# A change to a kernel

A Trainium2 kernel in raw Bass. Each change is traced through the code before it is run; then its result is given, and at the end why.

## The inputs

From the reference program:

~~~python
kernel_name = 'mk_conv_preact_d1_conv_nhwc32_d18857'
_drawn_inputs = setup_inputs
def setup_inputs(seed: int = 0):
    np.random.seed(seed)
    _w = jnp.asarray
    def _rec_inputs():
        import jax
        import jax.numpy as jnp
        _gk = jax.random.key(seed)
        x = 7.22e-05 + 1 * jax.random.normal(jax.random.fold_in(_gk, 1), (32, 256, 32, 32), jnp.float32)
        return x
    x = _rec_inputs()
    def _L0_conv_setup():
        import jax, jax.numpy as jnp
        import numpy as np
        B, C, W, H = (32, 256, 32, 32)
        key = jax.random.key(seed)
        ks = jax.random.split(key, 9)
        s = 1.0 / np.sqrt(C)
        return {'x': jax.random.normal(ks[0], (B, C, W, H), dtype=jnp.float32), 'Wq': jax.random.normal(ks[1], (C, C), dtype=jnp.float32) * s, 'bq': jax.random.normal(ks[2], (C,), dtype=jnp.float32) * 0.01, 'Wk': jax.random.normal(ks[3], (C, C), dtype=jnp.float32) * s, 'bk': jax.random.normal(ks[4], (C,), dtype=jnp.float32) * 0.01, 'Wv': jax.random.normal(ks[5], (C, C), dtype=jnp.float32) * s, 'bv': jax.random.normal(ks[6], (C,), dtype=jnp.float32) * 0.01, 'rel_h': jax.random.normal(ks[7], (1, C, 1, H), dtype=jnp.float32), 'rel_w': jax.random.normal(ks[8], (1, C, W, 1), dtype=jnp.float32)}
    _L0_conv_all = _L0_conv_setup()
    _L0_conv_in = {k: v for k, v in _L0_conv_all.items() if k in ('Wq', 'bq', 'Wk', 'bk', 'Wv', 'bv', 'rel_h', 'rel_w', )}
    del _L0_conv_all
    return {
        "x": x,
        "L0_conv_Wq": _L0_conv_in["Wq"],
        "L0_conv_bq": _L0_conv_in["bq"],
        "L0_conv_Wk": _L0_conv_in["Wk"],
        "L0_conv_bk": _L0_conv_in["bk"],
        "L0_conv_Wv": _L0_conv_in["Wv"],
        "L0_conv_bv": _L0_conv_in["bv"],
        "L0_conv_rel_h": _L0_conv_in["rel_h"],
        "L0_conv_rel_w": _L0_conv_in["rel_w"],
    }
def setup_inputs(seed=0):
    import zlib
    import numpy as np
    out = dict(_drawn_inputs(seed))
    spreads = {}
    factors = {'L0_conv_bk': 8.0, 'L0_conv_bv': 7.532}
    for name, (base, spread) in spreads.items():
        noise = np.random.default_rng([zlib.crc32(name.encode()), seed]).standard_normal(out[name].shape)
        drawn = base * np.exp(spread * noise) if base else spread * noise
        out[name] = jnp.asarray(drawn.astype(out[name].dtype))
    for name, factor in factors.items():
        out[name] = (out[name] * factor).astype(out[name].dtype)
    return out
~~~

## The kernel

This version passes the check below. Lines that stand in the diff are not repeated here, as marked.

~~~python
from contextlib import ExitStack
import concourse.bass as bass
from concourse import mybir
F32 = mybir.dt.float32
F32R = mybir.dt.float32r
ALU = mybir.AluOpType
ACT = mybir.ActivationFunctionType
AX = mybir.AxisListType
P = 128
GROUPS = 16
EPS = 1e-5
# ... lines 12 to 26 stand in the diff
    n = USES[part].index(use)
    if part == "ahead":
# ... lines 29 to 36 stand in the diff
    N = W * H
    KC = C // P
    T = N // P
# ... lines 40 to 49 stand in the diff
        def sb(name, shape, dt=F32):
            return ctx.enter_context(nc.sbuf_tensor(name, shape, dt))
        def sem(name):
            return ctx.enter_context(nc.semaphore(name))
        z_hi = sb("z_hi", [P, 2, KC, N], F32R)
        z_lo = sb("z_lo", [P, 2, KC, N], F32R)
        u_hi = sb("u_hi", [P, KC, N], F32R)
# ... lines 57 to 64 stand in the diff
        wvt_lo = sb("wvt_lo", [P, KC, C], F32R)
        front = sb("front", [P, KC, N])
# ... lines 67 to 72 stand in the diff
        wk_sb = sb("wk_sb", [P, KC, C])
        wv_sb = sb("wv_sb", [P, KC, C])
        bq_sb = sb("bq_sb", [P, KC])
        bv_sb = sb("bv_sb", [P, KC])
        rel_sb = sb("rel_sb", [P, KC, H + W])
        relq_sb = sb("relq_sb", [P, KC, H + W])
        relh_kb = sb("relh_kb", [P, KC, H])
        kb_sb = sb("kb_sb", [P, KC])
        ident = sb("ident", [P, P])
        share = sb("share", [P, P])
        power = sb("power", [P, GROUPS])
        part = sb("part", [P, 2, GROUPS])
        mean = sb("mean", [P, GROUPS])
        var_eps = sb("var_eps", [P, GROUPS])
        rstd = sb("rstd", [P, GROUPS])
        neg_max = sb("neg_max", [P, 2])
        row_sum = sb("row_sum", [P, 2])
        row_inv = sb("row_inv", [P, 2])
        scores = [ctx.enter_context(nc.psum_tensor(f"scores{i}", [P, N], F32)) for i in range(2)]
        sums = ctx.enter_context(nc.psum_tensor("sums", [P, KC, HALF], F32))
        stage = [ctx.enter_context(nc.psum_tensor(f"stage{i}", [P, Q], F32)) for i in range(2)]
        weights_in = sem("weights_in")
        x_in = sem("x_in")
        resid_in = [sem(f"resid_in{h}") for h in range(2)]
        stored = [sem(f"stored{h}") for h in range(2)]
        const_ready = sem("const_ready")
        prep_mm = sem("prep_mm")
        prep_hi = sem("prep_hi")
        prep_read = sem("prep_read")
        sum_done = sem("sum_done")
        sumsq_done = sem("sumsq_done")
        stat_mm = sem("stat_mm")
        centred = sem("centred")
        squared = sem("squared")
        rstd_done = sem("rstd_done")
        z_scaled = [sem(f"z_scaled{k}") for k in range(KC)]
        z_hi_done = sem("z_hi_done")
        z_lo_done = [sem(f"z_lo_done{k}") for k in range(KC)]
        u_mm = sem("u_mm")
        u_hi_done = sem("u_hi_done")
        u_ready = sem("u_ready")
        v_mm = sem("v_mm")
        v_hi_done = sem("v_hi_done")
        scores_ready = sem("scores_ready")
# ... lines 117 to 125 stand in the diff
        def bank_of(use, part):
            return stage[USES[part].index(use) % 2]
        def by_group(ap):
            return ap.rearrange("p (w g r) -> p w g r", g=GROUPS, r=H // GROUPS)
        def over_positions(stat):
            return stat.unsqueeze(1).unsqueeze(3).to_broadcast([P, W, GROUPS, H // GROUPS])
        def whole(ap):
            return ap.rearrange("p k n -> p (k n)")
        def grouped_sum_view(ap):
            return whole(ap).rearrange("p (w g r) -> p g w r", g=GROUPS, r=H // GROUPS)
        block = ctx.enter_context(nc.Block())
        @block.sync
        def _(sp):
# ... lines 139 to 166 stand in the diff
            def prepare_a():
                pe.wait_ge(weights_in, 16 * WEIGHT_LOADS)
                for m in range(KC):
                    for k in range(KC):
                        mm = pe.matmul(scores[0][:, m * C:(m + 1) * C], wq_sb[:, k, m * P:(m + 1) * P], wk_sb[:, k, :],
                                       start=(k == 0), stop=(k == KC - 1))
                mm.then_inc(prep_mm, 1)
            def prepare_rest():
                for k in range(KC):
                    for c in range(KC):
                        at = HALF + k * C + c * P
                        mm = pe.transpose(scores[0][:, at:at + P], wv_sb[:, c, k * P:(k + 1) * P], ident[:])
                mm.then_inc(prep_mm, 1)
                for m in range(KC):
                    for k in range(KC):
                        pe.matmul(sums[:, 0, m:m + 1], wk_sb[:, k, m * P:(m + 1) * P], bq_sb[:, k:k + 1],
                                  start=(k == 0), stop=(k == KC - 1))
                for m in range(KC):
                    at = m * (H + W)
                    for k in range(KC):
                        mm = pe.matmul(sums[:, 1, at:at + H + W], wq_sb[:, k, m * P:(m + 1) * P], rel_sb[:, k, :],
                                       start=(k == 0), stop=(k == KC - 1))
                mm.then_inc(prep_mm, 1)
            def stage_bank(use):
                if not isinstance(use, int) or use >= 2:
                    pe.wait_ge(stage_read, use - 1)
            def group_stat(b, nb, which, part_of):
                pe.wait_ge(sumsq_done if which is VAR else sum_done, nb + 1)
                stage_bank(stage_use(b, which, part_of))
                pe.matmul(bank_of(which, part_of)[:, 0:GROUPS], share[:], part[:, int(which is VAR), :],
                          start=True, stop=True).then_inc(stat_mm, 1)
            def u_chunk(b, nb, z, c, part_of):
                n, m = c // 2, c % 2
                stage_bank(stage_use(b, ("u", c), part_of))
                dst = bank_of(("u", c), part_of)
                at = slice(n * HALF, (n + 1) * HALF)
                for k in range(KC):
                    if c == 0:
                        pe.wait_ge(z_lo_done[k], nb + 1)
                    w = slice(m * P, (m + 1) * P)
                    pe.matmul(dst[:], at_hi[:, k, w], z_hi[:, z, k, at], start=(k == 0), stop=False)
                    pe.matmul(dst[:], at_hi[:, k, w], z_lo[:, z, k, at], start=False, stop=False)
                    mm = pe.matmul(dst[:], at_lo[:, k, w], z_hi[:, z, k, at], start=False, stop=(k == KC - 1))
                mm.then_inc(u_mm, 1)
            def v_chunk(b, z, c, part_of):
                stage_bank(stage_use(b, ("v", c), part_of))
                for j in range(2):
                    dst = bank_of(("v", c), part_of)[:, j * C:(j + 1) * C]
                    pos = slice((2 * c + j) * P, (2 * c + j + 1) * P)
                    for k in range(KC):
                        pe.matmul(dst, z_hi[:, z, k, pos], wvt_hi[:, k, :], start=(k == 0), stop=False)
                        pe.matmul(dst, z_hi[:, z, k, pos], wvt_lo[:, k, :], start=False, stop=False)
                        mm = pe.matmul(dst, z_lo[:, z, k, pos], wvt_hi[:, k, :], start=False, stop=(k == KC - 1))
                mm.then_inc(v_mm, 1)
# ... lines 221 to 278 stand in the diff
                            u_chunk(b, b + (c < 2), (z + (c < 2)) % 2, c, part_of)
                        elif kind == "v":
                            v_chunk(b, z, c, part_of)
                        else:
                            group_stat(b, b + 1, MEAN if kind == "mean" else VAR, part_of)
            pe.wait_ge(const_ready, 4)
            group_stat(0, 0, MEAN, "ahead")
            prepare_a()
            group_stat(0, 0, VAR, "ahead")
            prepare_rest()
            pe.wait_ge(prep_read, 2)
            u_chunk(0, 0, 0, 0, "ahead")
            u_chunk(0, 0, 0, 1, "ahead")
# ... lines 292 to 304 stand in the diff
                for tile, src in ((wq_sb, w_q), (wk_sb, w_k), (wv_sb, w_v)):
                    act.dma_start(tile[:], src.rearrange("(k p) c -> p k c", p=P)).then_inc(weights_in, 16)
                for tile, src in ((bq_sb, b_q), (bv_sb, b_v)):
                    for k in range(KC):
                        act.dma_start(tile[:, k:k + 1], src.rearrange("(k p a) -> k p a", p=P, a=1)[k]).then_inc(weights_in, 16)
                act.dma_start(rel_sb[:, :, 0:H], rel_h.rearrange("a (k p) b h -> p k (a b h)", p=P)).then_inc(weights_in, 16)
                act.dma_start(rel_sb[:, :, H:], rel_w.rearrange("a (k p) w b -> p k (a w b)", p=P)).then_inc(weights_in, 16)
                act.preload_act_table(ACT.Exp)
            def prepare_high():
                for n, dst in enumerate((at_hi, wvt_hi)):
                    act.wait_ge(prep_mm, n + 1)
                    act.activation(whole(dst[:]), scores[0][:, n * HALF:(n + 1) * HALF], ACT.Copy).then_inc(prep_hi, 1)
            def square(nb, prologue=False):
                for k in range(KC):
                    act.wait_ge(centred, k + 1 if prologue else nb * KC + KC)
                    act.activation(squares[:, k], front[:, k], ACT.Square).then_inc(squared, 1)
            def z_high(nb, z, first):
# ... lines 322 to 328 stand in the diff
                act.wait_ge(stage_read, use + 1)
                if free is not None:
                    act.wait_ge(scores_ready, free)
                act.activation(u_hi[:, m, n * HALF:(n + 1) * HALF], u_sum[:, c % 2, :], ACT.Copy).then_inc(u_hi_done, 1)
            def v_high(b, c, part_of):
                act.wait_ge(v_mm, b * 4 + c + 1)
                if part_of not in ("ahead", "first"):
# ... lines 336 to 386 stand in the diff
                for n, (hi, lo) in enumerate(((at_hi, at_lo), (wvt_hi, wvt_lo))):
                    dve.wait_ge(prep_hi, n + 1)
                    dve.tensor_tensor(whole(lo[:]), scores[0][:, n * HALF:(n + 1) * HALF], whole(hi[:]).bitcast(F32),
                                      ALU.subtract).then_inc(prep_read, 1)
            def prepare_bias():
                dve.wait_ge(prep_mm, 3)
                dve.tensor_copy(kb_sb[:], sums[:, 0, 0:KC]).then_inc(prep_read, 1)
                dve.tensor_copy(whole(relq_sb[:]), sums[:, 1, 0:KC * (H + W)]).then_inc(prep_read, 1)
                dve.wait_ge(prep_read, 4)
                dve.tensor_tensor(relh_kb[:], relq_sb[:, :, 0:H], kb_sb[:].unsqueeze(2).to_broadcast([P, KC, H]),
                                  ALU.add).then_inc(prep_read, 1)
            def prepare_r(m):
                dve.wait_ge(prep_read, 5)
                dve.tensor_tensor(r_bias[:, m, :].rearrange("p (w h) -> p w h", w=W),
                                  relq_sb[:, m, H:].unsqueeze(2).to_broadcast([P, W, H]),
                                  relh_kb[:, m, :].unsqueeze(1).to_broadcast([P, W, H]), ALU.add).then_inc(prep_read, 1)
            def sum_x(nb):
                dve.wait_ge(x_in, nb * 16 + 16)
                dve.tensor_reduce(part[:, 0, :], grouped_sum_view(front[:]), AX.XY, ALU.add).then_inc(sum_done, 1)
            def sum_squares(nb):
                dve.wait_ge(squared, nb * KC + KC)
                dve.tensor_reduce(part[:, 1, :], grouped_sum_view(squares[:]), AX.XY, ALU.add).then_inc(sumsq_done, 1)
            def read_mean(nb, part_of):
                dve.wait_ge(stat_mm, nb * 2 + 1)
                dve.tensor_copy(mean[:], bank_of(MEAN, part_of)[:, 0:GROUPS]).then_inc(stage_read, 1)
            def centre(nb, k, use):
                dve.wait_ge(stage_read, use + 1)
                f = by_group(front[:, k, :])
                dve.tensor_tensor(f, f, over_positions(mean[:]), ALU.subtract).then_inc(centred, 1)
            def read_var(nb, part_of):
                dve.wait_ge(stat_mm, nb * 2 + 2)
                dve.tensor_scalar(var_eps[:], bank_of(VAR, part_of)[:, 0:GROUPS], EPS, None, ALU.add).then_inc(stage_read, 1)
            def z_low(nb, z, k):
                dve.wait_ge(z_hi_done, nb * KC + k + 1)
                dve.tensor_tensor(z_lo[:, z, k, :], front[:, k, :], z_hi[:, z, k, :].bitcast(F32),
                                  ALU.subtract).then_inc(z_lo_done[k], 1)
            def u_add(b, c, part_of):
                n, m = c // 2, c % 2
                dve.wait_ge(u_mm, b * 4 + c + 1)
                if part_of == "ahead":
                    dve.wait_ge(prep_read, 5 + m + 1)
                else:
                    dve.wait_ge(u_ready, b * 4 + c - 1)
                dve.tensor_tensor(u_sum[:, c % 2, :], bank_of(("u", c), part_of)[:], r_bias[:, m, n * HALF:(n + 1) * HALF],
                                  ALU.add).then_inc(stage_read, 1)
            def u_low_ahead(c):
                dve.wait_ge(u_hi_done, c + 1)
                dve.tensor_tensor(u_lo[:, c, 0:HALF], u_sum[:, c, :], u_hi[:, c, 0:HALF].bitcast(F32),
                                  ALU.subtract).then_inc(u_ready, 1)
            def v_low(b, c, part_of):
                dve.wait_ge(v_hi_done, b * 4 + c + 1)
# ... lines 438 to 475 stand in the diff
                        elif kind == "v":
                            v_low(b, c, part_of)
                        elif kind == "mean":
                            read_mean(b + 1, part_of)
                        else:
                            read_var(b + 1, part_of)
# ... lines 482 to 489 stand in the diff
                            z_low(b + 1, (z + 1) % 2, 0)
            sum_x(0)
            read_mean(0, "ahead")
            for k in range(KC):
                centre(0, k, stage_use(0, MEAN, "ahead"))
            sum_squares(0)
            read_var(0, "ahead")
            prepare_low()
            dve.wait_ge(rstd_done, 1)
            f0 = by_group(front[:, 0, :])
            dve.tensor_tensor(f0, f0, over_positions(rstd[:]), ALU.mult).then_inc(z_scaled[0], 1)
            prepare_bias()
            z_low(0, 0, 0)
            z_low(0, 0, 1)
            for c in range(2):
                prepare_r(c)
                u_add(0, c, "ahead")
                u_low_ahead(c)
            v_low(0, 0, "ahead")
# ... lines 509 to 521 stand in the diff
                pool.memset(ident[:], 0.0).then_inc(const_ready, 1)
                pool.memset(share[:], 1.0 / COUNT).then_inc(const_ready, 1)
                pool.memset(power[:], -0.5).then_inc(const_ready, 1)
                pool.wait_ge(const_ready, 3)
                pool.affine_select(out=ident[:], in_=ident[:], compare_op=ALU.not_equal, fill=1.0, base=0,
                                   pattern=[[-1, P]], channel_multiplier=1).then_inc(const_ready, 1)
            def centre(nb, use):
                pool.wait_ge(stage_read, use + 1)
                f = by_group(front[:, 1, :])
                pool.tensor_tensor(f, f, over_positions(mean[:]), ALU.subtract).then_inc(centred, 1)
            def scale_z(nb, use, blocks=range(KC)):
                pool.wait_ge(stage_read, use + 1)
                pool.tensor_tensor(rstd[:], var_eps[:], power[:], ALU.pow).then_inc(rstd_done, 1)
                pool.wait_ge(rstd_done, nb + 1)
                for k in blocks:
                    f = by_group(front[:, k, :])
                    pool.tensor_tensor(f, f, over_positions(rstd[:]), ALU.mult).then_inc(z_scaled[k], 1)
            def z_low(nb, z):
                pool.wait_ge(z_hi_done, nb * 2 + 2)
                pool.tensor_tensor(z_lo[:, z, 1, :], front[:, 1, :], z_hi[:, z, 1, :].bitcast(F32),
                                   ALU.subtract).then_inc(z_lo_done[1], 1)
            def u_low(b, c):
                n, m = c // 2, c % 2
                at = slice(n * HALF, (n + 1) * HALF)
                pool.wait_ge(u_hi_done, b * 4 + c + 1)
                pool.tensor_tensor(u_lo[:, m, at], u_sum[:, c % 2, :], u_hi[:, m, at].bitcast(F32),
                                   ALU.subtract).then_inc(u_ready, 1)
            def batch(b, z, part_of="middle"):
                u_low(b, 2)
                u_low(b, 3)
                if part_of != "last":
                    centre(b + 1, stage_use(b, MEAN, part_of))
                    scale_z(b + 1, stage_use(b, VAR, part_of))
                    z_low(b + 1, (z + 1) % 2)
                    u_low(b + 1, 0)
                    u_low(b + 1, 1)
# ... lines 558 to 566 stand in the diff
    import concourse.bacc as bacc
    from concourse.bass_utils import run_bass_kernel_spmd
    names = ["x", "L0_conv_Wq", "L0_conv_bq", "L0_conv_Wk", "L0_conv_Wv", "L0_conv_bv", "L0_conv_rel_h", "L0_conv_rel_w"]
    nc = bacc.Bacc("TRN2", target_bir_lowering=False, num_devices=1)
    arrays, args = {}, []
    for name in names:
        a = np.ascontiguousarray(inputs[name])
        arrays[f"in_{name}"] = a
        args.append(nc.dram_tensor(f"in_{name}", a.shape, mybir.dt.from_np(a.dtype), kind="ExternalInput").ap())
    x = inputs["x"]
    args.append(nc.dram_tensor("out", x.shape, mybir.dt.from_np(np.dtype(x.dtype)), kind="ExternalOutput").ap())
    attention_block(nc, *args)
    result = run_bass_kernel_spmd(nc, [arrays], core_ids=[0])
    return result.results[0]["out"]
~~~

## The check

Each version is built for the chip and then run in the instruction-level simulator with its race detector on. The run must end, and the outputs must be finite and agree with the reference within bounds. A version can fail by a data race, a semaphore race, a deadlock, NaN or inf, wrong values, a read of memory that it has not written, or a refusal by the build. The simulator fills memory that was never written with NaN and refuses most reads of bytes that still belong to an earlier tile.

## Change 1, to the kernel above

~~~diff
--- before.py
+++ after.py
@@ -12,15 +12,14 @@
 STEPS = 8
 MEAN, VAR = ("mean", 0), ("var", 0)
 NEXT = [MEAN, VAR, ("u", 0), ("u", 1)]
-MIDDLE = {0: [("u", 2)], 1: [("u", 3), ("v", 0), MEAN], 2: [("v", 1)], 3: [("v", 2), VAR],
-          4: [("v", 3)], 5: [("u", 0)], 6: [("u", 1)], 7: []}
+MIDDLE = {0: [("u", 2)], 1: [("u", 3), MEAN], 2: [("v", 0)], 3: [("v", 1), VAR],
+          4: [("v", 2)], 5: [("u", 0)], 6: [("u", 1)], 7: [("v", 3)]}
 AHEAD = [*NEXT, ("v", 0), ("v", 1)]
-SLOTS = {"first": {**MIDDLE, 1: [("u", 3), MEAN], 2: [("v", 2)], 3: [VAR]}, "middle": MIDDLE,
+SLOTS = {"first": {**MIDDLE, 2: [], 3: [VAR]}, "middle": MIDDLE,
          "last": {s: [use for use in uses if use not in NEXT] for s, uses in MIDDLE.items()}}
-def in_order(slots, first_turned):
-    return [use for s in range(STEPS) for use in [("turn", s, 0), ("turn", s, 1)] * (s >= first_turned) + slots[s]]
-USES = {"ahead": AHEAD, "first": in_order(SLOTS["first"], 1), "middle": in_order(MIDDLE, 0),
-        "last": in_order(SLOTS["last"], 0), "tail": [("turn", 0, 0), ("turn", 0, 1)]}
+def in_order(slots):
+    return [use for s in range(STEPS) for use in slots[s]]
+USES = {"ahead": AHEAD, **{part: in_order(slots) for part, slots in SLOTS.items()}}
 PER_BATCH = len(USES["middle"])
 BEYOND = len(USES["ahead"]) + len(USES["first"]) - PER_BATCH
 def stage_use(b, use, part):
@@ -29,8 +28,6 @@
         return n
     if part == "first":
         return len(AHEAD) + n
-    if part == "tail":
-        n -= len(NEXT)
     return b * PER_BATCH + BEYOND + n
 def attention_block(nc, x, w_q, b_q, w_k, w_v, b_v, rel_h, rel_w, out):
     B, C, W, H = x.shape
@@ -40,10 +37,15 @@
     HALF = N // 2
     TH = T // 2
     Q = P * 4
+    Q32 = 32
+    QUADS = P // Q32
+    MOVES = QUADS * QUADS * 16
+    PAIRS = T // 2
+    UNITS = T
     WEIGHT_LOADS = 5 + 2 * KC
     COUNT = C * W * H // GROUPS
     assert KC == 2 and T == STEPS and HALF == Q and B % 2 == 0
-    assert PER_BATCH % 2 == 0 and all(len(uses) % 2 == 0 for uses in USES.values())
+    assert all(len(uses) % 2 == 0 for uses in USES.values())
     x_dram = x.rearrange("b (k p) w h -> b p k (w h)", p=P)
     out_dram = out.rearrange("b (k p) w h -> b p k (w h)", p=P)
     with ExitStack() as ctx:
@@ -57,8 +59,8 @@
         u_lo = sb("u_lo", [P, KC, N], F32R)
         v_hi = sb("v_hi", [P, T, C], F32R)
         v_lo = sb("v_lo", [P, T, C], F32R)
-        pt_hi = sb("pt_hi", [P, 2, T, HALF], F32R)
-        pt_lo = sb("pt_lo", [P, 2, T, HALF], F32R)
+        pt_hi = sb("pt_hi", [P, 2, 2, HALF], F32R)
+        pt_lo = sb("pt_lo", [P, 2, 2, HALF], F32R)
         at_hi = sb("at_hi", [P, KC, C], F32R)
         at_lo = sb("at_lo", [P, KC, C], F32R)
         wvt_hi = sb("wvt_hi", [P, KC, C], F32R)
@@ -67,6 +69,8 @@
         squares = sb("squares", [P, KC, N])
         resid = sb("resid", [P, 2, KC, HALF])
         probs = sb("probs", [P, 2, N])
+        blocks = sb("blocks", [P, 2, T, QUADS, 2 * Q32])
+        pt_raw = sb("pt_raw", [P, 2, T, HALF])
         u_sum = sb("u_sum", [P, 2, HALF])
         r_bias = sb("r_bias", [P, KC, N])
         wq_sb = sb("wq_sb", [P, KC, C])
@@ -117,9 +121,11 @@
         max_done = sem("max_done")
         exp_done = sem("exp_done")
         inv_done = sem("inv_done")
-        probs_ready = sem("probs_ready")
+        normed = sem("normed")
         turned = sem("turned")
+        moved = [sem(f"moved{m}") for m in range(PAIRS)]
         pt_hi_done = sem("pt_hi_done")
+        pt_lo_done = sem("pt_lo_done")
         pv_done = sem("pv_done")
         out_ready = sem("out_ready")
         stage_read = sem("stage_read")
@@ -139,28 +145,46 @@
             sp.dma_start(front[:], x_dram[0]).then_inc(x_in, 16)
             for h in range(2):
                 sp.dma_start(resid[:, h], x_dram[0, :, :, h * HALF:(h + 1) * HALF]).then_inc(resid_in[h], 16)
+            def move_pair(b, m, first):
+                h, slot = m // 2, m % 2
+                if slot == 0 and not first:
+                    sp.wait_ge(pt_lo_done, b * UNITS - UNITS + 4 * h + 4)
+                sp.wait_ge(turned, b * T + 2 * m + 2)
+                for i in range(QUADS):
+                    at = slice(i * P + slot * 2 * Q32, i * P + (slot + 1) * 2 * Q32)
+                    for j in range(QUADS):
+                        sp.dma_start(pt_raw[j * Q32:(j + 1) * Q32, h, :, at],
+                                     blocks[i * Q32:(i + 1) * Q32, slot, :, j, :]).then_inc(moved[m], 16)
             def store(b, h):
                 sp.wait_ge(out_ready, b * 4 + 2 * h + 2)
                 sp.dma_start(out_dram[b, :, :, h * HALF:(h + 1) * HALF], resid[:, h]).then_inc(stored[h], 16)
-                sp.wait_ge(stored[h], b * 16 + 16)
-            def batch(b, first=False, last=False):
-                if not last:
-                    for k in range(KC):
-                        sp.wait_ge(z_lo_done[k], b + 1)
-                    sp.dma_start(front[:], x_dram[b + 1]).then_inc(x_in, 16)
+            def load_resid(b, h):
+                sp.wait_ge(stored[h], b * 16)
+                sp.dma_start(resid[:, h], x_dram[b, :, :, h * HALF:(h + 1) * HALF]).then_inc(resid_in[h], 16)
+            def batch(b, first=False):
+                move_pair(b, 0, first)
                 if not first:
-                    for h in range(2):
-                        store(b - 1, h)
-                        sp.dma_start(resid[:, h], x_dram[b, :, :, h * HALF:(h + 1) * HALF]).then_inc(resid_in[h], 16)
+                    store(b - 1, 0)
+                move_pair(b, 1, first)
+                if not first:
+                    load_resid(b, 0)
+                move_pair(b, 2, first)
+                if not first:
+                    store(b - 1, 1)
+                move_pair(b, 3, first)
+                if not first:
+                    load_resid(b, 1)
             batch(0, first=True)
-            with sp.Fori(0, B // 2 - 1) as pair:
+            with sp.Fori(0, B // 2 - 2) as pair:
                 batch(pair * 2 + 1)
                 batch(pair * 2 + 2)
-            batch(B - 1, last=True)
+            for b in range(B - 3, B):
+                batch(b)
             store(B - 1, 0)
             for k in range(KC):
                 sp.wait_ge(out_ready, (B - 1) * 4 + KC + k + 1)
                 sp.dma_start(out_dram[B - 1, :, k, HALF:], resid[:, 1, k]).then_inc(stored[1], 16)
+            sp.wait_ge(stored[0], (B - 1) * 16 + 16)
             sp.wait_ge(stored[1], (B - 1) * 16 + KC * 16)
         @block.tensor
         def _(pe):
@@ -221,58 +245,42 @@
             def score_tile(b, z, s, first):
                 if not first or s >= 2:
                     pe.wait_ge(exp_done, b * T + s - 1)
-                i = slice(s * P, (s + 1) * P)
+                i = slice((s // TH) * HALF, (s // TH + 1) * HALF)
                 dst = [scores[s % 2][:, n * HALF:(n + 1) * HALF] for n in range(2)]
                 for k in range(KC):
                     if s % TH == 0:
                         pe.wait_ge(u_ready, b * 4 + 2 * (s // TH) + k + 1)
                     for w, m in ((u_hi, z_hi), (u_hi, z_lo), (u_lo, z_hi)):
                         for n in range(2):
-                            mm = pe.matmul(dst[n], w[:, k, i], m[:, z, k, n * HALF:(n + 1) * HALF],
+                            rows = w[:, k, i].rearrange("p (i s r) -> p s i r", s=TH, r=Q32)[:, s % TH]
+                            mm = pe.matmul(dst[n], rows, m[:, z, k, n * HALF:(n + 1) * HALF],
                                            start=(k == 0 and w is u_hi and m is z_hi), stop=(k == KC - 1 and w is u_lo))
                 mm.then_inc(scores_ready, 1)
-            def turn_tile(b, s, part_of):
-                pe.wait_ge(probs_ready, b * T + s)
-                for q in range(2):
-                    stage_bank(stage_use(b, ("turn", s, q), part_of))
-                    dst = bank_of(("turn", s, q), part_of)
-                    for j in range(4):
-                        at = (4 * q + j) * P
-                        mm = pe.transpose(dst[:, j * P:(j + 1) * P], probs[:, (s + 1) % 2, at:at + P], ident[:])
-                    mm.then_inc(turned, 1)
             def value_product(b, s, part_of):
-                quarter, h = (s + 3) % 4, 0 if s in (0, 5, 6, 7) else 1
-                if s == 5:
-                    pe.wait_ge(stage_read, stage_use(b, ("v", 3), part_of) + 1)
+                n, quarter = b * UNITS + s - 6, (s - 6) % 4
+                slot = s % 2
+                if s == 6:
+                    pe.wait_ge(stage_read, stage_use(b, ("v", 2), part_of) + 1)
                     if part_of != "first":
                         pe.wait_ge(out_ready, b * 4)
                 if s == 1:
-                    pe.wait_ge(stage_read, stage_use(b, ("turn", 0, 1), part_of) + 1)
+                    pe.wait_ge(stage_read, stage_use(b, ("u", 2), part_of))
+                if s == 2:
                     pe.wait_ge(out_ready, b * 4 - 2)
-                for j in range(2 * quarter, 2 * quarter + 2):
+                pe.wait_ge(pt_lo_done, n + 1)
+                for j in range(2):
+                    t = 2 * quarter + j
                     for c in range(KC):
                         w = slice(c * P, (c + 1) * P)
-                        pe.matmul(sums[:, c, :], v_hi[:, j, w], pt_hi[:, h, j, :], start=(j == 0), stop=False)
-                        pe.matmul(sums[:, c, :], v_hi[:, j, w], pt_lo[:, h, j, :], start=False, stop=False)
-                        mm = pe.matmul(sums[:, c, :], v_lo[:, j, w], pt_hi[:, h, j, :], start=False, stop=(j == T - 1))
+                        pe.matmul(sums[:, c, :], v_hi[:, t, w], pt_hi[:, slot, j, :], start=(t == 0), stop=False)
+                        pe.matmul(sums[:, c, :], v_hi[:, t, w], pt_lo[:, slot, j, :], start=False, stop=False)
+                        mm = pe.matmul(sums[:, c, :], v_lo[:, t, w], pt_hi[:, slot, j, :], start=False, stop=(t == T - 1))
                 mm.then_inc(pv_done, 1)
-            def last_value_product():
-                pe.wait_ge(stage_read, stage_use(B, ("turn", 0, 1), "tail") + 1)
-                pe.wait_ge(out_ready, B * 4 - 2)
-                for c in range(KC):
-                    for j in range(T):
-                        w = slice(c * P, (c + 1) * P)
-                        pe.matmul(sums[:, c, :], v_hi[:, j, w], pt_hi[:, 1, j, :], start=(j == 0), stop=False)
-                        pe.matmul(sums[:, c, :], v_hi[:, j, w], pt_lo[:, 1, j, :], start=False, stop=False)
-                        mm = pe.matmul(sums[:, c, :], v_lo[:, j, w], pt_hi[:, 1, j, :], start=False, stop=(j == T - 1))
-                    mm.then_inc(pv_done, 4 // KC)
             def batch(b, z, part_of="middle"):
                 first = part_of == "first"
                 for s in range(STEPS):
                     score_tile(b, z, s, first)
-                    if not first or s > 0:
-                        turn_tile(b, s, part_of)
-                    if not first or s >= 5:
+                    if not first or s >= 6:
                         value_product(b, s, part_of)
                     for kind, c in SLOTS[part_of][s]:
                         if kind == "u":
@@ -292,13 +300,14 @@
             v_chunk(0, 0, 0, "ahead")
             v_chunk(0, 0, 1, "ahead")
             batch(0, 0, "first")
-            with pe.Fori(0, B // 2 - 1) as pair:
+            with pe.Fori(0, B // 2 - 2) as pair:
                 batch(pair * 2 + 1, 1)
                 batch(pair * 2 + 2, 0)
+            batch(B - 3, 1)
+            batch(B - 2, 0)
             batch(B - 1, 1, "last")
-            value_product(B, 0, "tail")
-            turn_tile(B, 0, "tail")
-            last_value_product()
+            for s in range(6):
+                value_product(B, s, "last")
         @block.scalar
         def _(act):
             def prepare():
@@ -322,7 +331,7 @@
                 for k in range(KC):
                     act.wait_ge(z_scaled[k], nb + 1)
                     if k == 0 and not first:
-                        act.wait_ge(scores_ready, (nb - 1) * T)
+                        act.wait_ge(scores_ready, (nb - 1) * T + 1)
                     act.activation(z_hi[:, z, k, :], front[:, k, :], ACT.Copy).then_inc(z_hi_done, 1)
             def u_high(b, c, use, free):
                 n, m = c // 2, c % 2
@@ -336,51 +345,67 @@
                     act.wait_ge(pv_done, b * 8 - 3 + c)
                 act.activation(v_hi[:, 2 * c:2 * c + 2, :].rearrange("p j c -> p (j c)"),
                                bank_of(("v", c), part_of)[:], ACT.Copy).then_inc(v_hi_done, 1)
-            def turned_high(b, s, part_of):
-                t = (s - 1) % T
-                for q in range(2):
-                    act.wait_ge(turned, (b * T + s) * 2 - 1 + q)
-                    if q == 0 and t % TH == 0 and part_of != "first":
-                        act.wait_ge(pv_done, b * 8 - 4 + t)
-                    at = slice((t % TH) * P, (t % TH + 1) * P)
-                    act.activation(pt_hi[:, t // TH, 4 * q:4 * q + 4, at],
-                                   bank_of(("turn", s, q), part_of)[:].rearrange("p (j i) -> p j i", j=4), ACT.Copy).then_inc(pt_hi_done, 1)
+            def turned_high(b, s):
+                n, slot = b * UNITS + s - 5, (s - 5) % 2
+                h, quarter = (0 if s in (0, 5, 6, 7) else 1), (s - 5) % 4
+                if quarter == 0:
+                    landed = (b + 1 if s == 5 else b) * MOVES
+                    act.wait_ge(moved[2 * h], landed)
+                    act.wait_ge(moved[2 * h + 1], landed)
+                if not isinstance(n, int) or n >= 2:
+                    act.wait_ge(pv_done, n - 1)
+                act.activation(pt_hi[:, slot], pt_raw[:, h, 2 * quarter:2 * quarter + 2, :], ACT.Copy).then_inc(pt_hi_done, 1)
             def exponent(b, s, first):
                 act.wait_ge(max_done, b * T + s + 1)
                 if not first or s >= 2:
-                    act.wait_ge(turned, (b * T + s) * 2 - 2)
+                    act.wait_ge(turned, b * T + s - 1)
                 act.activation(probs[:, s % 2, :], scores[s % 2][:], ACT.Exp, bias=neg_max[:, s % 2:s % 2 + 1],
                                accum_out=row_sum[:, s % 2:s % 2 + 1]).then_inc(exp_done, 1)
-            def batch(b, z, part_of="middle"):
+            def normalise(b, s):
+                act.wait_ge(inv_done, b * T + s + 1)
+                act.activation(probs[:, s % 2, :], probs[:, s % 2, :], ACT.Copy,
+                               scale=row_inv[:, s % 2:s % 2 + 1]).then_inc(normed, 1)
+            def load_x(nb):
+                for k in range(KC):
+                    act.wait_ge(z_lo_done[k], nb)
+                act.dma_start(front[:], x_dram[nb]).then_inc(x_in, 16)
+            def batch(b, z, part_of="middle", load=True):
                 first, last = part_of == "first", part_of == "last"
                 for s in range(STEPS):
-                    if not first or s > 0:
-                        turned_high(b, s, part_of)
+                    if not first or s >= 5:
+                        turned_high(b, s)
+                    if s == 6 and load:
+                        load_x(b + 2)
                     exponent(b, s, first)
-                    if s == 2 and not last:
-                        square(b + 1)
+                    normalise(b, s)
                     for kind, c in SLOTS[part_of][s]:
                         if kind == "u":
                             u_high(b + (c < 2), c, stage_use(b, (kind, c), part_of),
                                    b * T + 4 if c < 2 else None if first else b * T)
                         elif kind == "v":
                             v_high(b, c, part_of)
+                    if s == 2 and not last:
+                        square(b + 1)
                     if s == 4 and not last:
                         z_high(b + 1, (z + 1) % 2, first)
             prepare()
             square(0, prologue=True)
             prepare_high()
             z_high(0, 0, True)
+            load_x(1)
             for c in range(2):
                 u_high(0, c, stage_use(0, ("u", c), "ahead"), None)
             for c in range(2):
                 v_high(0, c, "ahead")
             batch(0, 0, "first")
-            with act.Fori(0, B // 2 - 1) as pair:
+            with act.Fori(0, B // 2 - 2) as pair:
                 batch(pair * 2 + 1, 1)
                 batch(pair * 2 + 2, 0)
-            batch(B - 1, 1, "last")
-            turned_high(B, 0, "tail")
+            batch(B - 3, 1)
+            batch(B - 2, 0, load=False)
+            batch(B - 1, 1, "last", load=False)
+            for s in range(5):
+                turned_high(B, s)
         @block.vector
         def _(dve):
             def prepare_low():
@@ -438,38 +463,45 @@
                 at = slice(2 * c, 2 * c + 2)
                 dve.tensor_tensor(v_lo[:, at, :].rearrange("p j c -> p (j c)"), bank_of(("v", c), part_of)[:],
                                   v_hi[:, at, :].rearrange("p j c -> p (j c)").bitcast(F32), ALU.subtract).then_inc(stage_read, 1)
-            def turned_low(b, s, part_of):
-                t = (s - 1) % T
-                for q in range(2):
-                    at = slice((t % TH) * P, (t % TH + 1) * P)
-                    dve.wait_ge(pt_hi_done, (b * T + s) * 2 - 1 + q)
-                    dve.tensor_tensor(pt_lo[:, t // TH, 4 * q:4 * q + 4, at],
-                                      bank_of(("turn", s, q), part_of)[:].rearrange("p (j i) -> p j i", j=4),
-                                      pt_hi[:, t // TH, 4 * q:4 * q + 4, at].bitcast(F32), ALU.subtract).then_inc(stage_read, 1)
+            def turned_low(b, s):
+                n, slot = b * UNITS + s - 5, (s - 5) % 2
+                h, quarter = (0 if s in (0, 5, 6, 7) else 1), (s - 5) % 4
+                dve.wait_ge(pt_hi_done, n + 1)
+                dve.tensor_tensor(pt_lo[:, slot], pt_raw[:, h, 2 * quarter:2 * quarter + 2, :], pt_hi[:, slot].bitcast(F32),
+                                  ALU.subtract).then_inc(pt_lo_done, 1)
+            def turn(b, s, first):
+                m, slot = s // 2, (s // 2) % 2
+                if s % 2 == 0 and (not first or m >= 2):
+                    dve.wait_ge(moved[(m + 2) % PAIRS], (b + 1 if m >= 2 else b) * MOVES)
+                dve.wait_ge(normed, b * T + s + 1)
+                at = slice((s % 2) * Q32, (s % 2 + 1) * Q32)
+                dve.transpose(blocks[:, slot].rearrange("p t j r -> p (t j) r")[:, :, at],
+                              probs[:, s % 2, :].rearrange("p (j r) -> p j r", r=Q32)).then_inc(turned, 1)
             def row_max(b, s):
                 dve.wait_ge(scores_ready, b * T + s + 1)
                 dve.tensor_reduce(neg_max[:, s % 2:s % 2 + 1], scores[s % 2][:], AX.X, ALU.max, negate=True).then_inc(max_done, 1)
-            def normalise(b, s):
+            def invert(b, s):
                 at = slice(s % 2, s % 2 + 1)
                 dve.wait_ge(exp_done, b * T + s + 1)
                 dve.reciprocal(row_inv[:, at], row_sum[:, at]).then_inc(inv_done, 1)
-                dve.wait_ge(inv_done, b * T + s + 1)
-                dve.tensor_scalar(probs[:, s % 2, :], probs[:, s % 2, :], row_inv[:, at], None, ALU.mult).then_inc(probs_ready, 1)
-            def finish(b, h, last=False):
+            def finish(b, h):
                 dve.wait_ge(resid_in[h], b * 16 + 16)
+                dve.wait_ge(pv_done, b * UNITS + 4 * h + 4)
                 for c in range(KC):
-                    dve.wait_ge(pv_done, b * 8 + 4 * h + (4 // KC * (c + 1) if last else 4))
                     dve.scalar_tensor_tensor(out=resid[:, h, c, :], in0=sums[:, c, :], scalar=bv_sb[:, c:c + 1],
                                              in1=resid[:, h, c, :], op0=ALU.add, op1=ALU.add).then_inc(out_ready, 1)
             def batch(b, z, part_of="middle"):
                 first, last = part_of == "first", part_of == "last"
                 for s in range(STEPS):
                     row_max(b, s)
-                    if not first or s > 0:
-                        turned_low(b, s, part_of)
-                    normalise(b, s)
-                    if not first and s in (0, 4):
+                    if not first or s >= 5:
+                        turned_low(b, s)
+                    invert(b, s)
+                    if not first and s in (1, 5):
                         finish(b - 1, s // 4)
+                    if s == 2 and not last:
+                        centre(b + 1, 0, stage_use(b, MEAN, part_of))
+                    turn(b, s, first)
                     for kind, c in SLOTS[part_of][s]:
                         if kind == "u":
                             u_add(b + (c < 2), c, part_of)
@@ -482,8 +514,6 @@
                     if not last:
                         if s == 0 and not first:
                             sum_x(b + 1)
-                        if s == 1:
-                            centre(b + 1, 0, stage_use(b, MEAN, part_of))
                         if s == 2:
                             sum_squares(b + 1)
                         if s == 4:
@@ -509,13 +539,18 @@
             sum_x(1)
             v_low(0, 1, "ahead")
             batch(0, 0, "first")
-            with dve.Fori(0, B // 2 - 1) as pair:
+            with dve.Fori(0, B // 2 - 2) as pair:
                 batch(pair * 2 + 1, 1)
                 batch(pair * 2 + 2, 0)
+            batch(B - 3, 1)
+            batch(B - 2, 0)
             batch(B - 1, 1, "last")
+            turned_low(B, 0)
+            turned_low(B, 1)
             finish(B - 1, 0)
-            turned_low(B, 0, "tail")
-            finish(B - 1, 1, last=True)
+            for s in range(2, 5):
+                turned_low(B, s)
+            finish(B - 1, 1)
         @block.gpsimd
         def _(pool):
             def prepare():
@@ -558,9 +593,11 @@
             prepare()
             scale_z(0, stage_use(0, VAR, "ahead"), [1])
             batch(0, 0, "first")
-            with pool.Fori(0, B // 2 - 1) as pair:
+            with pool.Fori(0, B // 2 - 2) as pair:
                 batch(pair * 2 + 1, 1)
                 batch(pair * 2 + 2, 0)
+            batch(B - 3, 1)
+            batch(B - 2, 0)
             batch(B - 1, 1, "last")
 def kernel(**inputs):
     import numpy as np
~~~

### Trace

1. Diff in order.
 - `MIDDLE`, `SLOTS`, `USES`: turn uses leave the stage banks, v chunks shift, and the "tail" part with its `n -= len(NEXT)` goes.
 - Constants: `MOVES` = 4*4*16 = 256, `UNITS` = 8. The `PER_BATCH % 2` assert goes.
 - SBUF: `pt_hi`/`pt_lo` shrink, `blocks` and `pt_raw` are new.
 - Semaphores: `normed`, `moved[0..3]`, `pt_lo_done` are new, `probs_ready` goes.
 - SP: `move_pair`, `store`, `load_resid`. The x load goes to ACT as `load_x`.
 - PE: strided score rows, no turns, `value_product` in 8 units, and six trailing calls with part "last".
 - ACT: `turned_high` from `pt_raw`, `normalise`, `load_x`, `z_high` bound +1, order of `square`.
 - DVE: `turn` by 32x32 transpose, `turned_low`, `invert`, later `finish` and `centre`.
 - Pool and the rest: loops of B//2-2 pairs plus two static batches.

2. Space. `pt_hi` and `pt_lo` were 2*8*512*4 = 32768 bytes each, 65536 together. They become 8192 each, `blocks` is 2*8*4*64*4 = 16384, and `pt_raw` is 32768: 65536 again. No growth.

3. Does the new transpose place values correctly? `rows` takes column i*128 + (s%4)*32 + r as row 32i+r. The Trainium skill (VectorE) gives 32x32 blocks transposed independently, so `blocks[32i+a, slot, t, j, (s%2)*32+r]` holds probability of row 32i+r and key t*128+j*32+a. `move_pair` sends this to partition 32j+a, half h, column i*128+slot*64+(s%2)*32+r. With slot = (s//2)%2, that equals i*128+(s%4)*32+r. The layout matches `resid` columns.

4. Are `blocks` and `pt_raw` guarded? Each `moved[m]` gets 16 DMAs of 16 = 256 per batch. `turn` at s=0 waits `moved[2]` >= b*256, at s=4 `moved[0]` >= (b+1)*256: the previous user of that slot has been copied out. `move_pair(b,0)` waits `pt_lo_done` >= 8b-4, units 0..3 of b-1, and pair 2 waits 8b. Pairs 1 and 3 follow in SP's issue order. Waits use only full totals, as the DMA page asks. Reads of `pt_raw` by ACT wait `moved[0]`,`moved[1]` at s=5 and `moved[2]`,`moved[3]` at s=1. DVE follows through `pt_hi_done`. Closed.

5. Units. `turned_high(b,5)` is n=8b, slot 0, quarter 0; s=0 of the next batch is unit 3 of the former, quarter 3; s=1 is unit 4, half 1. `value_product` has n=8b+s-6, slot s%2, which equals n%2. ACT waits `pv_done` >= n-1, so unit n-2 has been consumed. `sums` restarts at s=6 after `out_ready` 4b and at s=2 after 4b-2. These hold.

6. `probs` and statistics: `exponent` s waits `turned` >= 8b+s-1, which covers tile s-2. `normalise` waits `inv_done`, which follows `exp_done`; `turn` waits `normed`. `row_inv` for s is rewritten only after `exp_done` of s, itself behind `turned` of s-2. Ordered.

7. z and x. `v_chunk(b,z,3)` now runs at step 7, after the next z has been produced in the other buffer. That buffer is rewritten one batch later under `scores_ready` >= (nb-1)*8+1. PE matmuls complete in program order by the TensorE page, so that count covers the chunk before it. `load_x(b+2)` waits both `z_lo_done` counts at b+2, so readers of `front` have ended. v overwrites wait `pv_done` >= 8b-3+c: c=0 needs the unit of step 2, c=3 the unit of step 5. All issued before their chunks.

8. Stage numbering. Ahead: MEAN, VAR, u0, u1, v0, v1 = 6. First: u2, u3, MEAN, VAR, v2, u0, u1, v3 = 8. Middle: u2, u3, MEAN, v0, v1, VAR, v2, u0, u1, v3 = 10. Last: u2, u3, v0, v1, v2, v3 = 6. `PER_BATCH` = 10 and `BEYOND` = 6+8-10 = 4. Batch 1 starts at 14, as counted; batch 31 starts at 314, and 14+30*10 = 314. Parities are even, so banks alternate across parts.

9. Is every PE wait on `stage_read` reachable? At s=6 in the first batch: `stage_use(0,v2)+1` = 6+4+1 = 11, reached by DVE's step 4. At s=1 of batch 1: `stage_use(1,("u",2))` = 14, which is v3 of the first batch read at its step 7. At s=1 of batch 31: 314, likewise reached. Then the trailing code: `for s in range(6): value_product(B, s, "last")`.

10. With B=32 and s=1 this issues `pe.wait_ge(stage_read, stage_use(b, ("u", 2), part_of))`. `USES["last"].index(("u", 2))` is 0, and part "last" falls to `return b * PER_BATCH + BEYOND + n` = 320+4+0 = 324.

11. How high can `stage_read` go? Its increments now stand in `read_mean`, `read_var`, `u_add` and `v_low` only; `turned_low` moved to `pt_lo_done`. The prologue gives 6, the first batch 8, batches 1..30 give 300, and the last gives 6: 320. The last batch omits the four `NEXT` uses, so its end is 314+6 = 320, while the formula for batch 32 assumes ten uses in batch 31. The removed tail branch subtracted exactly `len(NEXT)` = 4. After its batch loop DVE calls only `turned_low` and `finish`, neither raising `stage_read`. The wait for 324 stays unmet.

12. What follows the stop? `value_product(B,0,"last")` gives unit 250 (`pv_done` 251). Unit 251 is never issued, so `finish(B-1,0)`, waiting `pv_done` >= 31*8+4 = 252, never passes. SP's `store(B-1,0)` waits for it too. ACT's trailing `turned_high` calls also stop once they need further `pv_done`. Nothing outside these queues breaks the stop.

13. Forecast: the data movement through `blocks` and `pt_raw` is the densest new part and its waits close. The unreachable count 324 against 320 is certain on every schedule and is met after the last batch's steps; no race or refusal was found ahead of it. The run should hang in the epilogue.

Verdict before the run: it deadlocks (chance of passing: 3 in 100).

### Result

The version was refused by the build.

~~~text
AssertionError: matmul: the stationary operand (lhsT) lowers to [[2048, 128], [128, 4], [1, 32]], which must be a [K, M] pattern with exactly one free dimension (got 3 dims including the partition dim); slice or rearrange lhsT so its free dims merge (the compiler back end: "RHS AP can only have one free dimension")
  line 189, in attention_block: @block.tensor
  line 302, in _: batch(0, 0, "first")
  line 282, in batch: score_tile(b, z, s, first)
  line 256, in score_tile: mm = pe.matmul(dst[n], rows, m[:, z, k, n * HALF:(n + 1) * HALF],
~~~

## Trying a fix

The build stops at `score_tile`. Its `rows` takes column i*128 + (s%4)*32 + r, four runs of 32 columns set 128 apart, so the stationary operand lowers to [[2048, 128], [128, 4], [1, 32]], and only one free dimension is allowed. The change brought in this strided view; step 3 checked its placement, not its legality. The same columns can be made to lie contiguously in `u_hi` and `u_lo`. Both are elementwise results of `u_sum`, so permuting once in `u_add` serves the prologue and all batches, and `score_tile` can slice s*P to (s+1)*P again. Behind the refusal stands the stop of steps 10 and 11: the trailing call waits `stage_read` for 324, while only 320 increments exist. The four `NEXT` uses have to be subtracted there.

~~~diff
--- before.py
+++ after.py
@@ -246,5 +246,5 @@
                 if not first or s >= 2:
                     pe.wait_ge(exp_done, b * T + s - 1)
-                i = slice((s // TH) * HALF, (s // TH + 1) * HALF)
+                i = slice(s * P, (s + 1) * P)
                 dst = [scores[s % 2][:, n * HALF:(n + 1) * HALF] for n in range(2)]
                 for k in range(KC):
@@ -253,6 +253,5 @@
                     for w, m in ((u_hi, z_hi), (u_hi, z_lo), (u_lo, z_hi)):
                         for n in range(2):
-                            rows = w[:, k, i].rearrange("p (i s r) -> p s i r", s=TH, r=Q32)[:, s % TH]
-                            mm = pe.matmul(dst[n], rows, m[:, z, k, n * HALF:(n + 1) * HALF],
+                            mm = pe.matmul(dst[n], w[:, k, i], m[:, z, k, n * HALF:(n + 1) * HALF],
                                            start=(k == 0 and w is u_hi and m is z_hi), stop=(k == KC - 1 and w is u_lo))
                 mm.then_inc(scores_ready, 1)
@@ -265,5 +264,5 @@
                         pe.wait_ge(out_ready, b * 4)
                 if s == 1:
-                    pe.wait_ge(stage_read, stage_use(b, ("u", 2), part_of))
+                    pe.wait_ge(stage_read, stage_use(b, ("u", 2), "middle") - len(NEXT) * (part_of == "tail"))
                 if s == 2:
                     pe.wait_ge(out_ready, b * 4 - 2)
@@ -308,5 +307,5 @@
             batch(B - 1, 1, "last")
             for s in range(6):
-                value_product(B, s, "last")
+                value_product(B, s, "tail")
         @block.scalar
         def _(act):
@@ -453,5 +452,7 @@
                 else:
                     dve.wait_ge(u_ready, b * 4 + c - 1)
-                dve.tensor_tensor(u_sum[:, c % 2, :], bank_of(("u", c), part_of)[:], r_bias[:, m, n * HALF:(n + 1) * HALF],
+                dve.tensor_tensor(u_sum[:, c % 2, :].rearrange("p (s i r) -> p s i r", s=TH, r=Q32),
+                                  bank_of(("u", c), part_of)[:].rearrange("p (i s r) -> p s i r", s=TH, r=Q32),
+                                  r_bias[:, m, n * HALF:(n + 1) * HALF].rearrange("p (i s r) -> p s i r", s=TH, r=Q32),
                                   ALU.add).then_inc(stage_read, 1)
             def u_low_ahead(c):
~~~

Each stationary slice is now 128 adjacent columns holding the same rows in the same order, so `blocks` and `pt_raw` keep their layout. `u_add` uses three free dimensions, as the broadcast operand of `centre` already does. The epilogue wait becomes 320, which the last `v_low` reaches, and no space or increment is added. The risk left is the untried part that the refusal hid: the 32x32 `dve.transpose` on a strided output, the 64 moves per batch and their semaphore ordering. Chance of passing: 72 in 100.

The patched version passed the check.

The run confirms that the build accepts the contiguous slices and that the reordered `u_sum`, the new moves and the epilogue agree with the reference in the simulator; the patched version was not run on a chip. The patch cures the fault and gives up no part of the change. The 324 wait was never met in a run, so its hunk is not proven alone; only the arithmetic backs it. Permuting `r_bias` and the moving operand of `u_chunk` would give the same order in `u_sum`.

## Why change 1 failed

The deciding rule comes from the message: a matmul's stationary operand has exactly one free dimension. The position of an element within the row does not matter to it, only whether the free dims merge. Before the change, `i = slice(s * P, (s + 1) * P)` gave one contiguous run, so the rule was kept.

The second fault has its own rule: a wait for at least a count passes only if the program's increments add up to at least that count. The removed "tail" branch had kept the epilogue's count within reach.

On a chip. The build refuses this version, so no program exists and nothing reaches a chip.

The trace in hindsight. Step 3 is right about the placement but left a gap. It opened with "Does the new transpose place values correctly?" and closed with "The layout matches `resid` columns." It checked values only and did not ask whether a matmul accepts the strided view as its stationary operand. Writing `rows` as [step, count] pairs would have shown two free dims that do not merge, where the earlier `lhsT` had one. Step 13 then claimed "no race or refusal was found ahead of it", though no step had tested that operand's legality. Its forecast that the run should hang in the epilogue was false for this version, as the build refused it before any run.

The second fault, in steps 10 to 12, holds by arithmetic, but no run reached it: the build refusal comes first, and the patched version mends both at once.

To carry over. When a change turns a matmul's contiguous stationary slice into a rearranged view, write its [step, count] pairs and see whether the free dims merge into one. Do this before tracing semaphores, since correct element order does not show that the operand is accepted.
